# A change to a kernel

A Trainium2 kernel in raw Bass. Each change is traced through the code before it is run; then its result is given, and at the end why.

## The inputs

From the reference program:

~~~python
kernel_name = 'mk_xattn_ffn_d1_seqx_r4_2b2fab'
~~~

The reference program's inputs, by name, type and shape:

~~~text
x: float32 [16, 128, 256]
ctx_1024: float32 [16, 128, 256]
mask_Bx1x1xS2_ik0: int32 [16, 1, 1, 128]
mask_1x1xSxS2_ik0: int32 [1, 1, 128, 128]
L0_xattn_Wq: float32 [256, 256]
L0_xattn_bq: float32 [256]
L0_xattn_Wk: float32 [256, 256]
L0_xattn_bk: float32 [256]
L0_xattn_Wv: float32 [256, 256]
L0_xattn_bv: float32 [256]
L0_ffn_Ws1: float32 [256, 1024]
L0_ffn_bs1: float32 [1024]
L0_ffn_Ws2: float32 [512, 256]
L0_ffn_bs2: float32 [256]
L0_ffn_We1: float32 [12, 256, 1536]
L0_ffn_be1: float32 [12, 1536]
L0_ffn_We2: float32 [12, 768, 256]
L0_ffn_be2: float32 [12, 256]
L0_ffn_Wr: float32 [256, 12]
L0_ffn_br: float32 [12]
~~~

## The kernel

This version passes the check below. Parts that the changes do not touch are left out, as marked.

~~~python
import concourse.bass as bass
from concourse import mybir
P = 128
B, S, D = 16, 128, 256
H, HD = 16, 16
N = B * S
PAIRS = B // 2
E = 12
HR, HS = 3 * D, 2 * D
KC = D // P
TAU = 1.5
EPS = 1e-5
FILL = -1e30
TILES = N // P
SLOTS = (2 * N + (P - 1) * E + (E - 2)) // P
RING = 3
W1R, W2R = KC * 2 * HR, (HR // P) * D
W1S, W2S = KC * 2 * HS, (HS // P) * D
SLOT_W = 2 * (W1R + W2R)
VW = 2 * HD
ROWS = E + 2
BW = 2 * HR + D
SHARED_ROW, V_ROW = E, E + 1
C_ID, C_UP = 0, P
C_LOQ = 2 * P
C_LOB = C_LOQ + 1
C_ROW = C_LOB + 1
C_RANK = C_ROW + 1
C_SLOT = C_RANK + E
C_STEP = C_SLOT + SLOTS
C_ALL = C_STEP + E - 1
def build(nc, x_d, ctx_d, pad_d, sub_d, wq_d, wk_d, wv_d, bq_d, bk_d, bias_d, ws1_d, ws2_d, w1_d,
# ... lines 33 to 35 left out
    ALU, ACT, AX = mybir.AluOpType, mybir.ActivationFunctionType, mybir.AxisListType
    vec, act, pool, pe_ = nc.vector, nc.scalar, nc.gpsimd, nc.tensor
    xn2_dram = nc.dram_tensor("xn2_dram", (N, D), f32, kind="Internal").ap()
    rows_in = nc.dram_tensor("rows_in", (SLOTS * P, D), f32, kind="Internal").ap()
    rows_out = nc.dram_tensor("rows_out", (SLOTS * P, D), f32, kind="Internal").ap()
    at = [((nc.sbuf_base + 63) // 64) * 64]
    def size(shape, dt):
        n = 1
        for k in shape[1:]:
            n *= k
        return n * (2 if dt == bf16 else 4)
    offset_of = {}
    def put(name, shape, dt, where=at):
        t = nc.alloc_sbuf_tensor_at(name, shape, dt, offset=where[0])
        offset_of[name] = where[0]
        where[0] += (size(shape, dt) + 31) // 32 * 32
        return t
# ... lines 53 to 55 left out
    bias_tab = put("bias_tab", [2 * ROWS, BW], f32r)
    ident_b = put("ident_b", [P, P], bf16)
    upper_b = put("upper_b", [P, P], bf16)
    ones_b = put("ones_b", [P, P], bf16)
    sel_v = put("sel_v", [2 * ROWS, P], f32r)
    sel_s = put("sel_s", [2 * ROWS, P], f32r)
    sel_up = put("sel_up", [2 * ROWS, P], f32r)
    sel_down = put("sel_down", [2 * ROWS, P], f32r)
    wr = put("wr", [P, KC, E], f32)
    br = put("br", [P, E], f32)
# ... lines 66 to 78 left out
    rs2 = put("rs2", [P, 2], f32)
    w_top = put("w_top", [P, 2, TILES], f32)
    idx_top = put("idx_top", [P, 2, TILES], i32)
    tab_ring = put("tab_ring", [P, SLOTS], i32)
    tab_need = put("tab_need", [P, SLOTS], i32)
    tab_cum = put("tab_cum", [P, E], i32)
    sel_ind = put("sel_ind", [2 * ROWS, SLOTS], f32)
# ... lines 86 to 89 left out
    work_at = [at[0]]
    xTh = put("xTh", [P, KC, P], f32r)
    xTl = put("xTl", [P, KC, P], f32r)
    gel = [put(f"gel{u}", [P, HR // 2], f32) for u in range(2)]
    hid = [put(f"hid{u}", [P, HR // 2], f32) for u in range(2)]
    hTh = [put(f"hTh{u}", [P, 3, P], f32r) for u in range(2)]
    hTl = [put(f"hTl{u}", [P, 3, P], f32r) for u in range(2)]
    y_row = put("y_row", [P, D], f32)
    own = [at[0]]
    pad_b = put("pad_b", [P, B * S], i32, own)
    mask_b = put("mask_b", [P, B, S], bf16, own)
    xn2p = put("xn2p", [P, 2, D], f32, own)
    cbuf = put("cbuf", [P, 2, D], f32, own)
    assert own[0] <= nc.sbuf_top, own[0] - nc.sbuf_top
    low = [ring_at]
    wqh = put("wqh", [P, KC, 512], f32r, low)
    wql = put("wql", [P, KC, 512], f32r, low)
# ... lines 107 to 142 left out
    rt = [offset_of["pad_b"]]
# ... lines 144 to 146 left out
    pick2 = put("pick2", [P, TILES, E], f32, rt)
    chosen = put("chosen", [P, TILES, E], bf16, rt)
    pos = put("pos", [P, TILES, E], f32, rt)
    top = put("top", [P, 2, TILES], f32, rt)
    best = put("best", [P, TILES], f32, rt)
    ex = put("ex", [P, TILES], f32, rt)
    cnt_i = put("cnt_i", [P, E], i32, rt)
    cnt_s = put("cnt_s", [P, E], i32, rt)
    tiles_e = put("tiles_e", [P, E], f32, rt)
# ... lines 156 to 161 left out
    slot_e = put("slot_e", [P, SLOTS], f32, rt)
    slot_r = put("slot_r", [P, SLOTS], f32, rt)
    assert rt[0] <= nc.sbuf_top
    ga = [ring_at]
    gath = put("gath", [P, TILES, 2, D], f32, ga)
    ident = const[:, C_ID:C_ID + P]
    ps_s = nc.alloc_psum_tensor("ps_s", [P, 4, 512], f32)
    ps_t = nc.alloc_psum_tensor("ps_t", [P, 2, 512], f32)
    ps_o = nc.alloc_psum_tensor("ps_o", [P, 512], f32)
    ps_x = nc.alloc_psum_tensor("ps_x", [P, 512], f32)
    step_bank = [ps_x[:, :], ps_t[:, 1, :]]
    assert len(step_bank) == 2
    def sem(name):
        return nc.alloc_semaphore(name)
# ... lines 176 to 194 left out
    chosen_ready, ranks_ready, tables_ready, rows_ready, scattered, ex_ready, gap_ready = map(sem, (
        "chosen_ready", "ranks_ready", "tables_ready", "rows_ready", "scattered", "ex_ready", "gap_ready"))
    xrow_in, xt_ready, xt_hi, xt_lo = map(sem, ("xrow_in", "xt_ready", "xt_hi", "xt_lo"))
    up_ready = [sem("up_ready0"), sem("up_ready1")]
    gelu_done = [sem("gelu_done0"), sem("gelu_done1")]
    hid_done = [sem("hid_done0"), sem("hid_done1")]
    ht_ready = [sem("ht_ready0"), sem("ht_ready1")]
    ht_hi = [sem("ht_hi0"), sem("ht_hi1")]
    ht_lo = [sem("ht_lo0"), sem("ht_lo1")]
    y_ready, y_done, y_out, sel_up_ready, sel_down_ready = map(sem, (
        "y_ready", "y_done", "y_out", "sel_up_ready", "sel_down_ready"))
    raw1_in, raw2_in, conv_hi, converted = map(sem, ("raw1_in", "raw2_in", "conv_hi", "converted"))
    gathered = [sem(f"gathered{t}") for t in range(TILES)]
    combined, stored = sem("combined"), sem("stored")
    PLAN = [["cT", "xT", "k0"], ["v", "k1"], ["r", "q0"], ["q1", "l"]]
    PROJ = [s for unit in PLAN for s in unit if s not in "rl"]
    HI = [s for s in PROJ if s != "v"]
    def steps(n, first, last):
        return [s for s in PLAN[n] if (s not in "rl" or not first) and (s in "rl" or not last)]
    def before(p, n, k, first, last):
        base = len(PROJ) if first else 9 * p + 5
        return base + sum(len(steps(m, first, last)) for m in range(n)) + k
    def index_of(s, p, first, last):
        n = [s in unit for unit in PLAN].index(True)
        return before(p, n, steps(n, first, last).index(s), first, last)
    def each_pair(eng, body):
        body(0, 0, True, False)
        with eng.Fori(0, (PAIRS - 4) // 2) as i:
            body(i * 2 + 1, 1, False, False)
            body(i * 2 + 2, 0, False, False)
        body(PAIRS - 3, 1, False, False)
        body(PAIRS - 2, 0, False, False)
        body(PAIRS - 1, 1, False, True)
    UNITS = 4 * PAIRS
    ROUTED_IN = 3
    RANKS_AT = 256
    PAIR_STEPS_END = 9 * (PAIRS - 1) + 5 + 2
    block = nc.Block()
    with block:
        @block.sync
        def _(sp):
# ... lines 236 to 241 left out
            sp.dma_start(sub_b[:, :], sub_d).then_inc(mask_in, 16)
            sp.dma_start(pad_b[:, :], pad_d.partition_broadcast(P)).then_inc(mask_in, 16)
            sp.dma_start(x_all[:, 2 * D:].rearrange("p (t d) -> p t d", d=D),
                         x_d[2 * P:, :].rearrange("(t p) d -> p t d", p=P)).then_inc(x_rest_in, 16)
            sp.dma_start(wr[:, :, :], wr_d.rearrange("(c p) n -> p c n", p=P)).then_inc(router_in, 16)
            sp.dma_start(br[:, :], br_d.partition_broadcast(P)).then_inc(router_in, 16)
            def load_ctx(pp):
                sp.dma_start(cbuf[:, :, :], ctx_d[bass.ds(pp * 2 * P, 2 * P), :]
                             .rearrange("(t p) d -> p t d", p=P)).then_inc(ctx_in, 16)
# ... lines 251 to 254 left out
                         ws1_d.rearrange("(c p) n -> p c n", p=P)).then_inc(shared_in, 16)
            sp.dma_start(stage2[:, 0:W2S].rearrange("p (c n) -> p c n", n=D),
                         ws2_d.rearrange("(c p) n -> p c n", p=P)).then_inc(shared_in, 16)
            sp.wait_ge(zero_ready, 1)
            sp.dma_start(rows_in.rearrange("(s p) d -> p s d", p=P),
                         y_row[:, :].rearrange("p (o d) -> p o d", o=1).broadcast_to([P, SLOTS, D])).then_inc(zero_out, 16)
            def save_xn2(q):
                sp.wait_ge(xn2_ready, q + 1)
                sp.dma_start(xn2_all[:, bass.ds(q * 2 * D, 2 * D)], xn2p[:, :, :].rearrange("p t d -> p (t d)")).then_inc(xn2_saved, 16)
                sp.dma_start(xn2_dram[bass.ds(q * 2 * P, 2 * P), :].rearrange("(t p) d -> p t d", p=P),
                             xn2p[:, :, :]).then_inc(xn2_saved, 16)
            def load_row(src, t, s):
                if not (isinstance(t, int) and t == 0):
                    sp.wait_ge(xt_ready, t)
                sp.dma_start(xrow[:, :], src[bass.ds(s * P, P), :]).then_inc(xrow_in, 16)
            def pair(p, par, first, last):
                if not last:
                    sp.wait_ge(xb_ready, index_of("cT", p, first, last) + 1)
                    load_ctx(p + 2)
                if not first:
                    save_xn2(p - 1)
# ... lines 276 to 289 left out
            def store_y(s):
                sp.wait_ge(y_done, TILES + s + 1)
                sp.dma_start(rows_out[bass.ds(s * P, P), :], y_row[:, :]).then_inc(y_out, 16)
            for s in range(3):
                load_row(rows_in, s + TILES, s)
# ... lines 295 to 304 left out
        def _(pe):
            def transposes(dst, src, n):
                for c in range(KC):
                    for b in range(n):
                        last = pe_.transpose(dst[:, (c * n + b) * P:(c * n + b + 1) * P],
                                             src[:, b, c * P:(c + 1) * P], ident)
                return last
# ... lines 312 to 342 left out
            def router(s, q, idx, bank):
                pe.wait_ge(xb_free, idx - (0 if isinstance(idx, int) and idx == PAIR_STEPS_END + 1 else 1))
                ps = step_bank[bank]
                if s == "r":
                    pe.wait_ge(xn2_ready, q + 1)
                    last = transposes(ps, xn2p, 2)
                else:
                    for b in range(2):
                        for c in range(KC):
                            last = pe_.matmul(ps[:, b * E:(b + 1) * E], xn2T[:, c, b * P:(b + 1) * P], wr[:, c, :],
                                              start=c == 0, stop=c == KC - 1)
                last.then_inc(xb_ready, 1)
            def scores(p, par, n):
                b, u = n // 2, n % 2
                U = p * 4 + n
# ... lines 358 to 372 left out
            def prob_transposes(U, n, jj):
                pe.wait_ge(exp_done, U + 1)
                if not (isinstance(U, int) and U == 0 and jj == 0):
                    pe.wait_ge(pt_copied, 2 * U + jj)
                for g in range(4):
                    last = pe_.transpose(ps_t[:, 0, g * P:(g + 1) * P], prob[n % 2][:, jj, g, :], ident)
                last.then_inc(pt_ready, 1)
            def values(U, n, par, batch, jj):
                b, u = n // 2, n % 2
                pe.wait_ge(pt_copied, 2 * U + jj + 1)
                if u == 0 and jj == 0 and not (isinstance(batch, int) and batch == 0):
                    pe.wait_ge(normed, batch)
                for g in range(4):
                    h = 4 * g + 2 * u + jj
                    j = 2 * u + jj
                    last = pe_.matmul(ps_o[32 * j:32 * j + VW, g * P:(g + 1) * P], v_sb[par][:, b, h, :],
                                      probT[:, jj, g, :], start=True, stop=True)
                last.then_inc(pv_done, 1)
            def out_transposes(batch):
                pe.wait_ge(ot_copied, batch + 1)
                for g in range(4):
                    last = pe_.transpose(ps_o[:, g * P:(g + 1) * P], outT[:, g * P:(g + 1) * P], ident)
                last.then_inc(ot_ready, 1)
# ... lines 396 to 418 left out
                    def next_step():
                        if rest:
                            k, st = rest.pop(0)
                            idx, bank = before(p, n, k, first, last), before(par, n, k, first, last) % 2
                            if st in ("r", "l"):
                                router(st, p - 1, idx, bank)
                            else:
                                step(st, p + 1, 1 - par, idx, bank)
# ... lines 427 to 445 left out
            def up(t, s, u, routed, place):
                half_w = (HR if routed else HS) // 2
                w1 = W1R if routed else W1S
                full = 2 * (HR if routed else HS)
                if u == 0:
                    pe.wait_ge(xt_lo, t + 1)
                    if routed:
                        pe.wait_ge(sel_up_ready, s + 1)
                if not (isinstance(t, int) and t == 0):
                    pe.wait_ge(hid_done[u], t)
                for part in range(2):
                    out = ps_s[:, 2 * u + part, 0:half_w]
                    lo_col = part * (full // 2) + u * half_w
                    n = 0
                    for x, off in ((xTh, 0), (xTh, w1), (xTl, 0)):
                        for c in range(KC):
                            a = off + c * full + lo_col
                            pe_.matmul(out, x[:, c, :], weights(place, a, half_w), start=n == 0, stop=False)
                            n += 1
                    sel = sel_up if routed else sel_s
                    last = pe_.matmul(out, sel[:, :], bias_tab[:, lo_col:lo_col + half_w], start=False, stop=True)
                last.then_inc(up_ready[u], 1)
            def weights(place, a, width):
                return ring[:, bass.ds(place, 1), a:a + width].rearrange("p o n -> p (o n)")
            def hid_transposes(t, u, routed):
                nch = (HR if routed else HS) // 2 // P
                pe.wait_ge(hid_done[u], t + 1)
                if not (isinstance(t, int) and t == 0):
                    pe.wait_ge(ht_lo[u], t)
                for c in range(nch):
                    last = pe_.transpose(ps_t[:, u, c * P:(c + 1) * P], hid[u][:, c * P:(c + 1) * P], ident)
                last.then_inc(ht_ready[u], 1)
            def x_transposes(t):
                pe.wait_ge(xrow_in, (t + 1) * 16)
                if not (isinstance(t, int) and t == 0):
                    pe.wait_ge(xt_lo, t)
                for c in range(KC):
                    last = pe_.transpose(ps_x[:, c * P:(c + 1) * P], xrow[:, c * P:(c + 1) * P], ident)
                last.then_inc(xt_ready, 1)
            def down(t, s, routed, place):
                nch = (HR if routed else HS) // 2 // P
                w1 = W1R if routed else W1S
# ... lines 488 to 490 left out
                if routed:
                    pe.wait_ge(sel_down_ready, s + 1)
                if not (isinstance(t, int) and t == 0):
                    pe.wait_ge(y_done, t)
                n = 0
                for u in range(2):
# ... lines 497 to 503 left out
                pe_.matmul(ps_o[:, 0:D], sel[:, :], bias_tab[:, lo_col:lo_col + D], start=False, stop=True)\
                    .then_inc(y_ready, 1)
            def ranks():
                out = ps_x[:, RANKS_AT:RANKS_AT + (TILES + 1) * E]
# ... lines 508 to 522 left out
            x_transposes(0)
            def tile(t, s, routed, place, prev, prev_routed=None, last=False):
                if prev is not None:
                    hid_transposes(t - 1, 0, prev_routed)
                up(t, s, 0, routed, place)
                if prev is not None:
                    hid_transposes(t - 1, 1, prev_routed)
                up(t, s, 1, routed, place)
                if not last:
                    x_transposes(t + 1)
                if prev is not None:
                    down(t - 1, s - 1, prev_routed, prev)
            def ring_place(s):
                return pe.value_load(tab_ring[0:1, bass.ds(s, 1)], min_val=0, max_val=RING - 1)
            def expert_ready(s):
                need = pe.value_load(tab_need[0:1, bass.ds(s, 1)], min_val=2, max_val=E + 1)
                pe.wait_ge(converted, need)
            SH = RING - 1
            TURN = 3
# ... lines 542 to 547 left out
            with pe.Fori(0, (TILES - 1 - ROUTED_IN) // TURN) as i:
                for k in range(TURN):
                    s = i * TURN + (k + 1 + ROUTED_IN)
                    tile(s, s, False, SH, SH, False)
            pe.wait_ge(tables_ready, 1)
            place = ring_place(0)
            expert_ready(0)
            tile(TILES, 0, True, place, SH, False)
            turns = (SLOTS - 2) // TURN
# ... lines 557 to 574 left out
        def _(sc):
            sc.dma_start(const[:, :], const_d).then_inc(const_in, 16)
            sc.dma_start(bias_raw[:, :], bias_d).then_inc(bias_in, 16)
            sc.dma_start(bks[:, :], bk_d).then_inc(misc_in, 16)
            sc.dma_start(bqs[:, :], bq_d).then_inc(misc_in, 16)
            sc.wait_ge(const_in, 16)
            act.activation(ident_b[:, :], ident, ACT.Identity)
            act.activation(upper_b[:, :], const[:, C_UP:C_UP + P], ACT.Identity).then_inc(idents_ready, 1)
            def weights_hi(hi, raw, loaded):
                sc.wait_ge(loaded, 16)
                act.activation(hi[:, :, :], raw[:, :, :], ACT.Identity).then_inc(w_hi, 1)
            def step(s, pp, par, idx, bank):
                ps = step_bank[bank]
                sc.wait_ge(xb_ready, idx + 1)
                if s in ("xT", "cT"):
                    act.activation(aTh[s == "cT"][:, :, :], ps[:, :].rearrange("p (c n) -> p c n", c=KC),
                                   ACT.Identity).then_inc(xb_hi, 1)
                elif s[0] in "qk":
                    for gg in range(2):
# ... lines 594 to 606 left out
            EXP_AT = 1
            def prob_copy(U, jj):
                sc.wait_ge(pt_ready, 2 * U + jj + 1)
                if not (isinstance(U, int) and U == 0):
                    sc.wait_ge(pv_done, 2 * U + jj - 1)
                act.activation(probT[:, jj, :, :], ps_t[:, 0, :].rearrange("p (g t) -> p g t", g=4),
                               ACT.Identity).then_inc(pt_copied, 1)
            def out_copy(batch):
                sc.wait_ge(pv_done, batch * 4 + 4)
                act.activation(outT[:, :], ps_o[:, :], ACT.Identity).then_inc(ot_copied, 1)
            def exp(U, n):
                sc.wait_ge(shifted, U + 1)
                act.activation(prob[n % 2][:, :, :, :], prob[n % 2][:, :, :, :], ACT.Exp, scale=1.0 / HD ** 0.5)\
                    .then_inc(exp_done, 1)
            def router(s, idx, bank):
                if s == "r":
                    ps = step_bank[bank]
                    sc.wait_ge(xb_ready, idx + 1)
                    sc.wait_ge(xb_free, idx)
                    act.activation(xn2T[:, :, :], ps[:, :].rearrange("p (c n) -> p c n", c=KC), ACT.Identity)\
                        .then_inc(xb_free, 1)
            for k, s in enumerate(PROJ):
# ... lines 629 to 633 left out
                if s == "k0":
                    sc.wait_ge(misc_in, 32)
                if s == "q0":
                    sc.wait_ge(consts_ready, 1)
                step(s, 0, 0, k, k % 2)
            def pair(p, par, first, last):
                for n in range(4):
                    U = p * 4 + n - 1
                    rest = list(enumerate(steps(n, first, last)))
                    prev = not (first and n == 0)
                    def next_step():
                        if rest:
                            k, st = rest.pop(0)
                            idx, bank = before(p, n, k, first, last), before(par, n, k, first, last) % 2
                            if st in "rl":
                                router(st, idx, bank)
                            else:
                                step(st, p + 1, 1 - par, idx, bank)
# ... lines 652 to 668 left out
            router("r", PAIR_STEPS_END, PAIR_STEPS_END % 2)
            def gelu(t, u, routed):
                half_w = (HR if routed else HS) // 2
                sc.wait_ge(up_ready[u], t + 1)
                if not (isinstance(t, int) and t == 0):
                    sc.wait_ge(hid_done[u], t)
                act.activation(gel[u][:, 0:half_w], ps_s[:, 2 * u + 1, 0:half_w], ACT.Gelu)\
                    .then_inc(gelu_done[u], 1)
            def hid_hi(t, u, routed):
                nch = (HR if routed else HS) // 2 // P
                sc.wait_ge(ht_ready[u], t + 1)
                if not (isinstance(t, int) and t == 0):
                    sc.wait_ge(y_ready, t)
                act.activation(hTh[u][:, 0:nch, :], ps_t[:, u, 0:nch * P].rearrange("p (c n) -> p c n", c=nch),
                               ACT.Identity).then_inc(ht_hi[u], 1)
            def x_hi(t):
                sc.wait_ge(xt_ready, t + 1)
                if not (isinstance(t, int) and t == 0):
                    sc.wait_ge(up_ready[1], t)
                act.activation(xTh[:, :, :], ps_x[:, 0:D].rearrange("p (c n) -> p c n", c=KC), ACT.Identity)\
                    .then_inc(xt_hi, 1)
            def pick_up(s):
                if not (isinstance(s, int) and s == 0):
                    sc.wait_ge(up_ready[1], s + TILES)
                act.activation(sel_up[:, :], sel_ind[:, bass.ds(s, 1)].broadcast_to([2 * ROWS, P]), ACT.Identity)\
                    .then_inc(sel_up_ready, 1)
            def pick_down(s):
                if not (isinstance(s, int) and s == 0):
                    sc.wait_ge(y_ready, s + TILES)
                act.activation(sel_down[:, :], sel_ind[:, bass.ds(s, 1)].broadcast_to([2 * ROWS, P]), ACT.Identity)\
                    .then_inc(sel_down_ready, 1)
            def tile(t, s, routed, prev_routed=None, last=False):
                if prev_routed is not None:
                    hid_hi(t - 1, 0, prev_routed)
                gelu(t, 0, routed)
                if prev_routed is not None:
                    hid_hi(t - 1, 1, prev_routed)
                    if prev_routed:
                        pick_down(s - 1)
                gelu(t, 1, routed)
                if not last:
                    x_hi(t + 1)
                    if routed:
                        pick_up(s + 1)
            x_hi(0)
            tile(0, 0, False)
            with sc.Fori(1, TILES) as s:
                tile(s, s, False, False)
            sc.wait_ge(tables_ready, 1)
            pick_up(0)
            tile(TILES, 0, True, False)
            with sc.Fori(1, SLOTS - 1) as s:
                tile(s + TILES, s, True, True)
            tile(TILES + SLOTS - 1, SLOTS - 1, True, True, True)
            hid_hi(TILES + SLOTS - 1, 0, True)
            hid_hi(TILES + SLOTS - 1, 1, True)
            pick_down(SLOTS - 1)
            sc.wait_ge(gap_ready, 1)
            act.activation(ex[:, :], ex[:, :], ACT.Exp).then_inc(ex_ready, 1)
        @block.vector
        def _(ve):
            own_steps = [0]
            def chain(ins):
                own_steps[0] += 1
                ins.then_inc(vstep, 1)
                ve.wait_ge(vstep, own_steps[0])
            def ln1_stats(pp):
                for b in range(2):
                    vec.bn_stats(bn1[:, b, :], x_all[:, bass.ds((pp * 2 + b) * D, D)]).then_inc(ln1_bn, 1)
                ve.wait_ge(ln1_bn, pp * 2 + 2)
                vec.memset(tick[:, :], 0.0)
                for b in range(2):
                    last = vec.bn_aggr(mv1[:, b, :], bn1[:, b, :])
                last.then_inc(ln1_var, 1)
            def ln1_apply(pp):
                ve.wait_ge(ln1_rs, pp + 1)
                for b in range(2):
                    last = vec.tensor_scalar(xn1[:, b, :], x_all[:, bass.ds((pp * 2 + b) * D, D)], mv1[:, b, 0:1],
                                             rs1[:, b:b + 1], ALU.subtract, ALU.mult)
                last.then_inc(xn1_ready, 1)
# ... lines 749 to 765 left out
            def weights_lo(lo, raw, hi, n):
                ve.wait_ge(w_hi, n + 1)
                vec.tensor_tensor(lo[:, :, :], raw[:, :, :], hi[:, :, :].bitcast(f32), ALU.subtract).then_inc(w_ready, 1)
# ... lines 769 to 787 left out
            def router(s, q, idx, bank):
                ps = step_bank[bank]
                if s == "l":
                    ve.wait_ge(xb_ready, idx + 1)
                    vec.tensor_tensor(logits[:, bass.ds(q * 2, 2), :], ps[:, 0:2 * E].rearrange("p (t e) -> p t e", e=E),
                                      br[:, :].rearrange("p (o e) -> p o e", o=1).broadcast_to([P, 2, E]), ALU.add)\
                        .then_inc(xb_free, 1)
# ... lines 795 to 837 left out
            def norm(p, b):
                ve.wait_ge(ot_ready, p * 2 + b + 1)
                o = ps_o[:, :].rearrange("p (h d) -> p h d", d=VW)
                vec.reciprocal(rden[:, :], o[:, :, HD]).then_inc(nstep, 1)
                ve.wait_ge(nstep, (p * 2 + b) * 2 + 1)
                vec.tensor_tensor(att[:, :].rearrange("p (h d) -> p h d", d=HD), o[:, :, 0:HD],
                                  rden[:, :].rearrange("p (h o) -> p h o", o=1).broadcast_to([P, H, HD]), ALU.mult)\
                    .then_inc(normed, 1)
# ... lines 846 to 858 left out
            def ln2_apply(q):
                ve.wait_ge(ln2_rs, q + 1)
                if not (isinstance(q, int) and q == 0):
                    ve.wait_ge(xn2_saved, q * 32)
                for b in range(2):
                    last = vec.tensor_scalar(xn2p[:, b, :], x_all[:, bass.ds((q * 2 + b) * D, D)], mv2[:, b, 0:1],
                                             rs2[:, b:b + 1], ALU.subtract, ALU.mult)
                last.then_inc(xn2_ready, 1)
# ... lines 867 to 898 left out
            def over_experts(a):
                return a.rearrange("p (t o) -> p t o", o=1).broadcast_to(three)
            def over_tiles(a):
                return a.rearrange("p (o e) -> p o e", o=1).broadcast_to(wide)
            rank = const[:, C_RANK:C_RANK + E].rearrange("p (o e) -> p o e", o=1).broadcast_to(three)
            def choose(k, pick):
# ... lines 905 to 913 left out
                else:
                    vec.tensor_tensor(ex[:, :], top[:, 1, :], top[:, 0, :], ALU.subtract).then_inc(gap_ready, 1)
                    vec.tensor_tensor(chosen[:, :, :], pick1[:, :, :], pick2[:, :, :], ALU.add).then_inc(chosen_ready, 1)
            def first_rows():
                ve.wait_ge(ranks_ready, 1)
                vec.tensor_copy(rank_sb[:, :], ps_x[:, RANKS_AT:RANKS_AT + (TILES + 1) * E]).then_inc(ranks_copied, 1)
                vec.memset(ones_e[:, :], 1.0)
                ve.wait_ge(ranks_copied, 1)
                chain(vec.tensor_scalar(cnt_i[:, :], rank_sb[:, TILES * E:], float(P - 1), None, ALU.add))
                chain(vec.tensor_scalar(cnt_s[:, :], cnt_i[:, :], 7, None, ALU.logical_shift_right))
                chain(vec.tensor_scalar(tiles_e[:, :], cnt_s[:, :], 1.0, None, ALU.max))
                chain(vec.tensor_tensor_scan(cum_e[:, :], ones_e[:, :], tiles_e[:, :], 0.0, ALU.mult, ALU.add))
                chain(vec.tensor_tensor(base_e[:, :], cum_e[:, :], tiles_e[:, :], ALU.subtract))
                chain(vec.tensor_scalar(base_e[:, :], base_e[:, :], float(P), None, ALU.mult))
            def row_numbers(k, pick):
                if k == 0:
                    chain(vec.tensor_tensor(pos[:, :, :], rank_sb[:, 0:TILES * E].rearrange("p (t e) -> p t e", e=E),
                                            base_e[:, :].rearrange("p (o e) -> p o e", o=1).broadcast_to(three), ALU.add))
                chain(vec.tensor_tensor(eq[:, :, :], pos[:, :, :], pick[:, :, :], ALU.mult))
                chain(vec.tensor_reduce(best[:, :], eq[:, :, :], AX.X, ALU.add))
                last = vec.tensor_copy(idx_top[:, k, :], best[:, :])
                if k == 0:
                    chain(last)
                else:
                    last.then_inc(rows_ready, 1)
            def tile_tables():
                vec.tensor_scalar(tab_cum[:, :], cum_e[:, :], float(TILES), None, ALU.add)
                chain(vec.tensor_tensor(past[:, :, :],
                                        const[:, C_SLOT:C_SLOT + SLOTS].rearrange("p (s o) -> p s o", o=1).broadcast_to(wide),
                                        over_tiles(cum_e[:, 0:E - 1]), ALU.is_ge))
                chain(vec.tensor_reduce(slot_e[:, :], past[:, :, :], AX.X, ALU.add))
                chain(vec.tensor_tensor(past2[:, :, :], past[:, :, :], over_tiles(const[:, C_STEP:C_STEP + E - 1]), ALU.mult))
                chain(vec.tensor_reduce(slot_r[:, :], past2[:, :, :], AX.X, ALU.add))
                vec.tensor_copy(tab_ring[:, :], slot_r[:, :])
                vec.tensor_scalar(tab_need[:, :], slot_e[:, :], 2.0, None, ALU.add)
                vec.tensor_scalar(sel_ind[:, :], slot_e[0:2 * ROWS, :], const[0:2 * ROWS, C_ROW:C_ROW + 1], None,
                                  ALU.is_equal).then_inc(tables_ready, 1)
            def choice_weights():
                ve.wait_ge(ex_ready, 1)
                chain(vec.tensor_scalar(top[:, 0, :], ex[:, :], 1.0, None, ALU.add))
                chain(vec.reciprocal(w_top[:, 0, :], top[:, 0, :]))
                chain(vec.tensor_tensor(w_top[:, 1, :], w_top[:, 0, :], ex[:, :], ALU.mult))
            def gate(t, u, routed):
                half_w = (HR if routed else HS) // 2
                ve.wait_ge(gelu_done[u], t + 1)
                if not (isinstance(t, int) and t == 0):
                    ve.wait_ge(ht_ready[u], t)
                vec.tensor_tensor(hid[u][:, 0:half_w], ps_s[:, 2 * u, 0:half_w], gel[u][:, 0:half_w], ALU.mult)\
                    .then_inc(hid_done[u], 1)
            def hid_lo(t, u, routed):
                nch = (HR if routed else HS) // 2 // P
                ve.wait_ge(ht_hi[u], t + 1)
                vec.tensor_tensor(hTl[u][:, 0:nch, :], ps_t[:, u, 0:nch * P].rearrange("p (c n) -> p c n", c=nch),
                                  hTh[u][:, 0:nch, :].bitcast(f32), ALU.subtract).then_inc(ht_lo[u], 1)
            def x_lo(t):
                ve.wait_ge(xt_hi, t + 1)
                vec.tensor_tensor(xTl[:, :, :], ps_x[:, 0:D].rearrange("p (c n) -> p c n", c=KC),
                                  xTh[:, :, :].bitcast(f32), ALU.subtract).then_inc(xt_lo, 1)
            def y_copy(t, s, routed):
                ve.wait_ge(y_ready, t + 1)
                if routed:
                    if not (isinstance(s, int) and s == 0):
                        ve.wait_ge(y_out, 16 * s)
                    vec.tensor_copy(y_row[:, :], ps_o[:, 0:D]).then_inc(y_done, 1)
                else:
                    a = x_all[:, bass.ds(s * D, D)]
                    vec.tensor_tensor(a, ps_o[:, 0:D], a, ALU.add).then_inc(y_done, 1)
            def tile(t, s, routed, prev_routed=None, last=False):
                if prev_routed is not None:
                    hid_lo(t - 1, 0, prev_routed)
                gate(t, 0, routed)
                if prev_routed is not None:
                    hid_lo(t - 1, 1, prev_routed)
                gate(t, 1, routed)
                if not last:
                    x_lo(t + 1)
                if prev_routed is not None:
                    y_copy(t - 1, s - 1 if routed == prev_routed else TILES - 1, prev_routed)
            x_lo(0)
            tile(0, 0, False)
            ve.wait_ge(xb_free, PAIR_STEPS_END + 2)
            choose(0, pick1)
# ... lines 996 to 1004 left out
            tile_tables()
            with ve.Fori(ROUTED_IN + 3, TILES) as s:
                tile(s, s, False, False)
            tile(TILES, 0, True, False)
            with ve.Fori(1, SLOTS - 1) as s:
                tile(s + TILES, s, True, True)
            tile(TILES + SLOTS - 1, SLOTS - 1, True, True, True)
# ... lines 1012 to 1023 left out
        def _(gp):
            def rstd(var_sem, out_sem, mv, ve_t, rs_t, q, step_sem):
                gp.wait_ge(var_sem, q + 1)
                pool.tensor_tensor(ve_t[:, :], mv[:, :, 1], eps[:, :], ALU.add).then_inc(step_sem, 1)
                gp.wait_ge(step_sem, q + 1)
                pool.tensor_tensor(rs_t[:, :], ve_t[:, :], half[:, :], ALU.pow).then_inc(out_sem, 1)
            def convert(src, hi_ap, lo_ap, count):
                pool.tensor_scalar(hi_ap, src, 1.0, 0.0, ALU.mult, ALU.add).then_inc(conv_hi, 1)
                gp.wait_ge(conv_hi, count)
                return pool.tensor_tensor(lo_ap, src, hi_ap.bitcast(f32), ALU.subtract)
            gp.wait_ge(setup_ready, 1)
            rstd(ln1_var, ln1_rs, mv1, ve1, rs1, 0, pstep)
            rstd(ln1_var, ln1_rs, mv1, ve1, rs1, 1, pstep)
            gp.wait_ge(shared_in, 32)
            SH = RING - 1
            convert(stage1[:, 0:W1S], ring[:, SH, 0:W1S], ring[:, SH, W1S:2 * W1S], 1)
            convert(stage2[:, 0:W2S], ring[:, SH, 2 * W1S:2 * W1S + W2S],
                    ring[:, SH, 2 * W1S + W2S:2 * W1S + 2 * W2S], 2).then_inc(converted, 1)
            def load_raw1(e):
                gp.dma_start(stage1[:, :].rearrange("p (c n) -> p c n", c=KC),
                             w1_d[e, :, :].rearrange("(c p) n -> p c n", p=P)).then_inc(raw1_in, 16)
            def load_raw2(e):
                gp.dma_start(stage2[:, :].rearrange("p (c n) -> p c n", n=D),
                             w2_d[e, :, :].rearrange("(c p) n -> p c n", p=P)).then_inc(raw2_in, 16)
            gp.wait_ge(converted, 1)
            load_raw1(0)
            load_raw2(0)
            def pair(p, par, first, last):
                if not first:
                    rstd(ln2_var, ln2_rs, mv2, ve2, rs2, p - 1, pstep2)
                if not last and not (isinstance(p, int) and p + 2 >= PAIRS):
                    rstd(ln1_var, ln1_rs, mv1, ve1, rs1, p + 2, pstep)
            each_pair(gp, pair)
            rstd(ln2_var, ln2_rs, mv2, ve2, rs2, PAIRS - 1, pstep2)
            def expert(e):
                r = e % RING
                gp.wait_ge(raw1_in, 16 * (e + 1))
                convert(stage1[:, :], ring[:, r, 0:W1R], ring[:, r, W1R:2 * W1R], 2 * e + 3).then_inc(pconv, 1)
                gp.wait_ge(pconv, e + 1)
                if e + 1 < E:
                    load_raw1(e + 1)
                gp.wait_ge(raw2_in, 16 * (e + 1))
                convert(stage2[:, :], ring[:, r, 2 * W1R:2 * W1R + W2R], ring[:, r, 2 * W1R + W2R:], 2 * e + 4)\
                    .then_inc(converted, 1)
                gp.wait_ge(converted, e + 2)
                if e + 1 < E:
                    load_raw2(e + 1)
            gp.wait_ge(pv_done, 2 * UNITS)
            gp.wait_ge(normed, B)
            gp.wait_ge(xb_free, PAIR_STEPS_END + 2)
            expert(0)
            gp.wait_ge(rows_ready, 1)
            gp.wait_ge(zero_out, 16)
            gp.wait_ge(xn2_saved, 32 * PAIRS)
            for t in range(TILES):
                for k in range(2):
                    gp.indirect_dma_start(
                        out=rows_in, out_offset=bass.IndirectOffsetOnAxis(ap=idx_top[:, k, t:t + 1], axis=0),
                        in_=xn2_all[:, t * D:(t + 1) * D], in_offset=None).then_inc(scattered, 16)
            expert(1)
            gp.wait_ge(tables_ready, 1)
            for e in range(2, E):
                if e == 2:
                    gp.wait_ge(y_done, TILES)
                else:
                    done = gp.value_load(tab_cum[0:1, e - RING:e - RING + 1], min_val=1, max_val=SLOTS + TILES)
                    gp.wait_ge(y_done, done)
                    pool.tensor_tensor(ptick[:, :], half[:, 0:1], half[:, 0:1], ALU.add)
                expert(e)
            gp.wait_ge(y_done, TILES + SLOTS)
            gp.wait_ge(y_out, 16 * SLOTS)
            for t in range(TILES):
                for k in range(2):
# ... lines 1097 to 1100 left out
def kernel(**inputs):
# ... lines 1102 to 1105 left out
    def arr(name):
        return np.ascontiguousarray(inputs[name])
    def heads(w):
        v = w.reshape(w.shape[:-1] + (4, 4, 1, HD))
        return np.ascontiguousarray(np.broadcast_to(v, w.shape[:-1] + (4, 4, 2, HD)))
# ... lines 1111 to 1115 left out
    bias = np.zeros((2, ROWS, BW), np.float32)
# ... lines 1117 to 1139 left out
    args = [nc.dram_tensor(f"in_{n}", a.shape, mybir.dt.from_np(a.dtype), kind="ExternalInput").ap()
            for n, a in arrays.items()]
    out = nc.dram_tensor("out_0", (N, D), mybir.dt.float32, kind="ExternalOutput").ap()
# ... lines 1143 to 1146 left out
~~~

## The check

Each version is built for the chip and then run in the instruction-level simulator with its race detector on. The run must end, and the outputs must be finite and agree with the reference within bounds. A version can fail by a data race, a semaphore race, a deadlock, NaN or inf, wrong values, a read of memory that it has not written, or a refusal by the build. The simulator fills memory that was never written with NaN and refuses most reads of bytes that still belong to an earlier tile.

## Change 1, to the kernel above

~~~diff
--- before.py
+++ after.py
@@ -59,7 +59,6 @@
     ones_b = put("ones_b", [P, P], bf16)
     sel_v = put("sel_v", [2 * ROWS, P], f32r)
     sel_s = put("sel_s", [2 * ROWS, P], f32r)
-    sel_up = put("sel_up", [2 * ROWS, P], f32r)
     sel_down = put("sel_down", [2 * ROWS, P], f32r)
     wr = put("wr", [P, KC, E], f32)
     br = put("br", [P, E], f32)
@@ -79,6 +78,8 @@
     rs2 = put("rs2", [P, 2], f32)
     w_top = put("w_top", [P, 2, TILES], f32)
     idx_top = put("idx_top", [P, 2, TILES], i32)
+    top = put("top", [P, 2, TILES], f32)
+    ex = put("ex", [P, TILES], f32)
     tab_ring = put("tab_ring", [P, SLOTS], i32)
     tab_need = put("tab_need", [P, SLOTS], i32)
     tab_cum = put("tab_cum", [P, E], i32)
@@ -90,8 +91,7 @@
     work_at = [at[0]]
     xTh = put("xTh", [P, KC, P], f32r)
     xTl = put("xTl", [P, KC, P], f32r)
-    gel = [put(f"gel{u}", [P, HR // 2], f32) for u in range(2)]
-    hid = [put(f"hid{u}", [P, HR // 2], f32) for u in range(2)]
+    ag = [put(f"ag{u}", [P, 2, HR // 2], f32) for u in range(2)]
     hTh = [put(f"hTh{u}", [P, 3, P], f32r) for u in range(2)]
     hTl = [put(f"hTl{u}", [P, 3, P], f32r) for u in range(2)]
     y_row = put("y_row", [P, D], f32)
@@ -100,6 +100,7 @@
     mask_b = put("mask_b", [P, B, S], bf16, own)
     xn2p = put("xn2p", [P, 2, D], f32, own)
     cbuf = put("cbuf", [P, 2, D], f32, own)
+    up_bias_s = put("up_bias_s", [P, 2, HS], f32, own)
     assert own[0] <= nc.sbuf_top, own[0] - nc.sbuf_top
     low = [ring_at]
     wqh = put("wqh", [P, KC, 512], f32r, low)
@@ -147,9 +148,7 @@
     pick2 = put("pick2", [P, TILES, E], f32, rt)
     chosen = put("chosen", [P, TILES, E], bf16, rt)
     pos = put("pos", [P, TILES, E], f32, rt)
-    top = put("top", [P, 2, TILES], f32, rt)
     best = put("best", [P, TILES], f32, rt)
-    ex = put("ex", [P, TILES], f32, rt)
     cnt_i = put("cnt_i", [P, E], i32, rt)
     cnt_s = put("cnt_s", [P, E], i32, rt)
     tiles_e = put("tiles_e", [P, E], f32, rt)
@@ -162,6 +161,10 @@
     slot_e = put("slot_e", [P, SLOTS], f32, rt)
     slot_r = put("slot_r", [P, SLOTS], f32, rt)
     assert rt[0] <= nc.sbuf_top
+    assert rt[0] <= offset_of["up_bias_s"]
+    ub = [offset_of["pad_b"]]
+    up_bias = put("up_bias", [P, RING, 2, HR], f32, ub)
+    assert ub[0] <= nc.sbuf_top and offset_of["up_bias_s"] >= offset_of["up_bias"] + 2 * 2 * HR * 4
     ga = [ring_at]
     gath = put("gath", [P, TILES, 2, D], f32, ga)
     ident = const[:, C_ID:C_ID + P]
@@ -196,13 +199,15 @@
         "chosen_ready", "ranks_ready", "tables_ready", "rows_ready", "scattered", "ex_ready", "gap_ready"))
     xrow_in, xt_ready, xt_hi, xt_lo = map(sem, ("xrow_in", "xt_ready", "xt_hi", "xt_lo"))
     up_ready = [sem("up_ready0"), sem("up_ready1")]
+    up_copied = [sem("up_copied0"), sem("up_copied1")]
+    first_bias_in, up_bias_in = sem("first_bias_in"), sem("up_bias_in")
     gelu_done = [sem("gelu_done0"), sem("gelu_done1")]
     hid_done = [sem("hid_done0"), sem("hid_done1")]
     ht_ready = [sem("ht_ready0"), sem("ht_ready1")]
     ht_hi = [sem("ht_hi0"), sem("ht_hi1")]
     ht_lo = [sem("ht_lo0"), sem("ht_lo1")]
-    y_ready, y_done, y_out, sel_up_ready, sel_down_ready = map(sem, (
-        "y_ready", "y_done", "y_out", "sel_up_ready", "sel_down_ready"))
+    y_ready, y_done, y_out, shared_bias_in, sel_down_ready = map(sem, (
+        "y_ready", "y_done", "y_out", "shared_bias_in", "sel_down_ready"))
     raw1_in, raw2_in, conv_hi, converted = map(sem, ("raw1_in", "raw2_in", "conv_hi", "converted"))
     gathered = [sem(f"gathered{t}") for t in range(TILES)]
     combined, stored = sem("combined"), sem("stored")
@@ -255,6 +260,8 @@
                          ws1_d.rearrange("(c p) n -> p c n", p=P)).then_inc(shared_in, 16)
             sp.dma_start(stage2[:, 0:W2S].rearrange("p (c n) -> p c n", n=D),
                          ws2_d.rearrange("(c p) n -> p c n", p=P)).then_inc(shared_in, 16)
+            sp.dma_start(up_bias_s[:, :, :].rearrange("p a n -> p (a n)"),
+                         bias_d[SHARED_ROW, 0:2 * HS].partition_broadcast(P)).then_inc(shared_bias_in, 16)
             sp.wait_ge(zero_ready, 1)
             sp.dma_start(rows_in.rearrange("(s p) d -> p s d", p=P),
                          y_row[:, :].rearrange("p (o d) -> p o d", o=1).broadcast_to([P, SLOTS, D])).then_inc(zero_out, 16)
@@ -449,10 +456,8 @@
                 full = 2 * (HR if routed else HS)
                 if u == 0:
                     pe.wait_ge(xt_lo, t + 1)
-                    if routed:
-                        pe.wait_ge(sel_up_ready, s + 1)
                 if not (isinstance(t, int) and t == 0):
-                    pe.wait_ge(hid_done[u], t)
+                    pe.wait_ge(up_copied[u], t)
                 for part in range(2):
                     out = ps_s[:, 2 * u + part, 0:half_w]
                     lo_col = part * (full // 2) + u * half_w
@@ -460,10 +465,8 @@
                     for x, off in ((xTh, 0), (xTh, w1), (xTl, 0)):
                         for c in range(KC):
                             a = off + c * full + lo_col
-                            pe_.matmul(out, x[:, c, :], weights(place, a, half_w), start=n == 0, stop=False)
+                            last = pe_.matmul(out, x[:, c, :], weights(place, a, half_w), start=n == 0, stop=n == 5)
                             n += 1
-                    sel = sel_up if routed else sel_s
-                    last = pe_.matmul(out, sel[:, :], bias_tab[:, lo_col:lo_col + half_w], start=False, stop=True)
                 last.then_inc(up_ready[u], 1)
             def weights(place, a, width):
                 return ring[:, bass.ds(place, 1), a:a + width].rearrange("p o n -> p (o n)")
@@ -473,7 +476,7 @@
                 if not (isinstance(t, int) and t == 0):
                     pe.wait_ge(ht_lo[u], t)
                 for c in range(nch):
-                    last = pe_.transpose(ps_t[:, u, c * P:(c + 1) * P], hid[u][:, c * P:(c + 1) * P], ident)
+                    last = pe_.transpose(ps_t[:, u, c * P:(c + 1) * P], ag[u][:, 0, c * P:(c + 1) * P], ident)
                 last.then_inc(ht_ready[u], 1)
             def x_transposes(t):
                 pe.wait_ge(xrow_in, (t + 1) * 16)
@@ -550,6 +553,7 @@
                     s = i * TURN + (k + 1 + ROUTED_IN)
                     tile(s, s, False, SH, SH, False)
             pe.wait_ge(tables_ready, 1)
+            pe.wait_ge(first_bias_in, 16)
             place = ring_place(0)
             expert_ready(0)
             tile(TILES, 0, True, place, SH, False)
@@ -669,11 +673,8 @@
             router("r", PAIR_STEPS_END, PAIR_STEPS_END % 2)
             def gelu(t, u, routed):
                 half_w = (HR if routed else HS) // 2
-                sc.wait_ge(up_ready[u], t + 1)
-                if not (isinstance(t, int) and t == 0):
-                    sc.wait_ge(hid_done[u], t)
-                act.activation(gel[u][:, 0:half_w], ps_s[:, 2 * u + 1, 0:half_w], ACT.Gelu)\
-                    .then_inc(gelu_done[u], 1)
+                sc.wait_ge(up_copied[u], t + 1)
+                act.activation(ag[u][:, 1, 0:half_w], ag[u][:, 1, 0:half_w], ACT.Gelu).then_inc(gelu_done[u], 1)
             def hid_hi(t, u, routed):
                 nch = (HR if routed else HS) // 2 // P
                 sc.wait_ge(ht_ready[u], t + 1)
@@ -687,11 +688,6 @@
                     sc.wait_ge(up_ready[1], t)
                 act.activation(xTh[:, :, :], ps_x[:, 0:D].rearrange("p (c n) -> p c n", c=KC), ACT.Identity)\
                     .then_inc(xt_hi, 1)
-            def pick_up(s):
-                if not (isinstance(s, int) and s == 0):
-                    sc.wait_ge(up_ready[1], s + TILES)
-                act.activation(sel_up[:, :], sel_ind[:, bass.ds(s, 1)].broadcast_to([2 * ROWS, P]), ACT.Identity)\
-                    .then_inc(sel_up_ready, 1)
             def pick_down(s):
                 if not (isinstance(s, int) and s == 0):
                     sc.wait_ge(y_ready, s + TILES)
@@ -700,23 +696,19 @@
             def tile(t, s, routed, prev_routed=None, last=False):
                 if prev_routed is not None:
                     hid_hi(t - 1, 0, prev_routed)
-                gelu(t, 0, routed)
-                if prev_routed is not None:
                     hid_hi(t - 1, 1, prev_routed)
                     if prev_routed:
                         pick_down(s - 1)
-                gelu(t, 1, routed)
+                gelu(t, 0, routed)
                 if not last:
                     x_hi(t + 1)
-                    if routed:
-                        pick_up(s + 1)
+                gelu(t, 1, routed)
             x_hi(0)
             tile(0, 0, False)
             with sc.Fori(1, TILES) as s:
                 tile(s, s, False, False)
+            tile(TILES, 0, True, False)
             sc.wait_ge(tables_ready, 1)
-            pick_up(0)
-            tile(TILES, 0, True, False)
             with sc.Fori(1, SLOTS - 1) as s:
                 tile(s + TILES, s, True, True)
             tile(TILES + SLOTS - 1, SLOTS - 1, True, True, True)
@@ -953,12 +945,22 @@
                 chain(vec.tensor_scalar(top[:, 0, :], ex[:, :], 1.0, None, ALU.add))
                 chain(vec.reciprocal(w_top[:, 0, :], top[:, 0, :]))
                 chain(vec.tensor_tensor(w_top[:, 1, :], w_top[:, 0, :], ex[:, :], ALU.mult))
+            def add_bias(t, u, routed, place):
+                half_w = (HR if routed else HS) // 2
+                cols = slice(u * half_w, (u + 1) * half_w)
+                if routed:
+                    bias = up_bias[:, bass.ds(place, 1), :, cols].rearrange("p o a n -> p (o a) n")
+                else:
+                    bias = up_bias_s[:, :, cols]
+                ve.wait_ge(up_ready[u], t + 1)
+                if not (isinstance(t, int) and t == 0):
+                    ve.wait_ge(ht_ready[u], t)
+                vec.tensor_tensor(ag[u][:, :, 0:half_w], ps_s[:, 2 * u:2 * u + 2, 0:half_w], bias, ALU.add)\
+                    .then_inc(up_copied[u], 1)
             def gate(t, u, routed):
                 half_w = (HR if routed else HS) // 2
                 ve.wait_ge(gelu_done[u], t + 1)
-                if not (isinstance(t, int) and t == 0):
-                    ve.wait_ge(ht_ready[u], t)
-                vec.tensor_tensor(hid[u][:, 0:half_w], ps_s[:, 2 * u, 0:half_w], gel[u][:, 0:half_w], ALU.mult)\
+                vec.tensor_tensor(ag[u][:, 0, 0:half_w], ag[u][:, 0, 0:half_w], ag[u][:, 1, 0:half_w], ALU.mult)\
                     .then_inc(hid_done[u], 1)
             def hid_lo(t, u, routed):
                 nch = (HR if routed else HS) // 2 // P
@@ -979,16 +981,22 @@
                     a = x_all[:, bass.ds(s * D, D)]
                     vec.tensor_tensor(a, ps_o[:, 0:D], a, ALU.add).then_inc(y_done, 1)
             def tile(t, s, routed, prev_routed=None, last=False):
+                place = None
+                if routed:
+                    place = ve.value_load(tab_ring[0:1, bass.ds(s, 1)], min_val=0, max_val=RING - 1)
                 if prev_routed is not None:
                     hid_lo(t - 1, 0, prev_routed)
-                gate(t, 0, routed)
+                add_bias(t, 0, routed, place)
                 if prev_routed is not None:
                     hid_lo(t - 1, 1, prev_routed)
-                gate(t, 1, routed)
+                gate(t, 0, routed)
                 if not last:
                     x_lo(t + 1)
+                add_bias(t, 1, routed, place)
+                gate(t, 1, routed)
                 if prev_routed is not None:
                     y_copy(t - 1, s - 1 if routed == prev_routed else TILES - 1, prev_routed)
+            ve.wait_ge(shared_bias_in, 16)
             x_lo(0)
             tile(0, 0, False)
             ve.wait_ge(xb_free, PAIR_STEPS_END + 2)
@@ -1005,6 +1013,7 @@
             tile_tables()
             with ve.Fori(ROUTED_IN + 3, TILES) as s:
                 tile(s, s, False, False)
+            ve.wait_ge(tables_ready, 1)
             tile(TILES, 0, True, False)
             with ve.Fori(1, SLOTS - 1) as s:
                 tile(s + TILES, s, True, True)
@@ -1055,14 +1064,22 @@
                     rstd(ln1_var, ln1_rs, mv1, ve1, rs1, p + 2, pstep)
             each_pair(gp, pair)
             rstd(ln2_var, ln2_rs, mv2, ve2, rs2, PAIRS - 1, pstep2)
+            def load_up_bias(e):
+                gp.dma_start(up_bias[:, e % RING, :, :].rearrange("p a n -> p (a n)"),
+                             bias_d[e, 0:2 * HR].partition_broadcast(P))\
+                    .then_inc(up_bias_in if e else first_bias_in, 16)
             def expert(e):
                 r = e % RING
+                if e > 0:
+                    load_up_bias(e)
                 gp.wait_ge(raw1_in, 16 * (e + 1))
                 convert(stage1[:, :], ring[:, r, 0:W1R], ring[:, r, W1R:2 * W1R], 2 * e + 3).then_inc(pconv, 1)
                 gp.wait_ge(pconv, e + 1)
                 if e + 1 < E:
                     load_raw1(e + 1)
                 gp.wait_ge(raw2_in, 16 * (e + 1))
+                if e > 0:
+                    gp.wait_ge(up_bias_in, 16 * e)
                 convert(stage2[:, :], ring[:, r, 2 * W1R:2 * W1R + W2R], ring[:, r, 2 * W1R + W2R:], 2 * e + 4)\
                     .then_inc(converted, 1)
                 gp.wait_ge(converted, e + 2)
@@ -1080,8 +1097,9 @@
                     gp.indirect_dma_start(
                         out=rows_in, out_offset=bass.IndirectOffsetOnAxis(ap=idx_top[:, k, t:t + 1], axis=0),
                         in_=xn2_all[:, t * D:(t + 1) * D], in_offset=None).then_inc(scattered, 16)
+            gp.wait_ge(tables_ready, 1)
+            load_up_bias(0)
             expert(1)
-            gp.wait_ge(tables_ready, 1)
             for e in range(2, E):
                 if e == 2:
                     gp.wait_ge(y_done, TILES)
~~~

### Trace

1. The hunks, in order.
- `sel_up` goes (512 B). `top` and `ex` leave the `rt` scratch for permanent space (192 B).
- `gel` and `hid` become `ag[u]` `[P, 2, 384]`. `up_bias_s` is added at the end of `own`, and `up_bias` `[P, 3, 2, 768]` overlays `pad_b` onward.
- New semaphores: `up_copied[2]`, `first_bias_in`, `up_bias_in`, `shared_bias_in`. `sel_up_ready` goes.
- SP loads `up_bias_s`.
- PE `up` loses its bias matmul and the `sel_up_ready` wait, and waits `up_copied` instead of `hid_done`. It waits `first_bias_in` before the first routed tile.
- ACT runs gelu in place on `ag`, loses `pick_up`, and reorders `tile`. Its `tables_ready` wait moves after tile 16.
- DVE gains `add_bias`, a `value_load`, a `shared_bias_in` wait and a `tables_ready` wait.
- Pool gains `load_up_bias`, and its `tables_ready` wait moves before `expert(1)`.

2. Overlay bytes, relative to `pad_b`.
- `pad_b` is 0..8192, `mask_b` ..12288, `xn2p` ..14336, `cbuf` ..16384, `up_bias_s` 16384..20480.
- One `up_bias` slot is 2*768*4 = 6144 B: slot 0 is 0..6144, slot 1 is ..12288, slot 2 is ..18432.
- Slots 0 and 1 therefore cover the routing scratch. Slot 2 covers `xn2p`, `cbuf` and half of `up_bias_s`. The new assert needs 16384 >= 12288, which holds.
- `assert rt[0] <= offset_of["up_bias_s"]`: the printed scratch is `[16,12]` arrays of 768 B, two arrays of 43*11*4 = 1892 B and small ones. That is well below 16384.
- `own` grows by 4096 and the permanent part shrinks by 320. The full total cannot be formed because put lines are left out. The ring is 110592 B, and the pieces printed or implied come near, but not visibly over, the 208 KiB usable.

3. Does load 0 or load 1 overwrite live routing scratch? Pool does `gp.wait_ge(tables_ready, 1)` and then `load_up_bias(0)`. `tables_ready` is incremented by the last instruction of `tile_tables`, the `sel_ind` write. The earlier DVE readers of `slot_e` and `slot_r` precede it in that queue, which the Trainium skill's PSUM page calls strict FIFO. PE's read of `chosen` ends in `ranks_ready`, which DVE waited on. The only late users, `ex` (ACT Exp at the end) and `top` (`choice_weights`), were moved out of `rt`. No printed scratch reader remains after `tables_ready`.

4. Does slot 2 overwrite `up_bias_s` while it is still read? Expert 2 starts with `gp.wait_ge(y_done, TILES)`. The 16th increment is `y_copy(15)` in DVE's tile 16, after every `add_bias` of tiles 0..15. `xn2p` is free by `xn2_saved >= 256` and the final `xb_free` wait. `cbuf` readers are far behind.

5. Slot reuse. Expert 3 writes slot 0 after `y_done >= tab_cum[0]` = 16 + tiles of expert 0. Each tile's `y_copy` follows its two `add_bias` reads on DVE and is also reached through `hid_done`, the transposes and `down`. Expert 11 waits `tab_cum[8]` the same way. Closed.

6. Who fills the bias before `add_bias`?
- Tile 0: `ve.wait_ge(shared_bias_in, 16)`, one DMA, incremented by 16.
- Tile 16: the chain is `first_bias_in` 16, PE `up`, `up_ready`, DVE.
- Expert e >= 1: Pool waits `up_bias_in >= 16*e` before the second convert raises `converted` to e+2, and PE waits `need = e + 2`. Only one `up_bias_in` load is in flight, since load e+1 is issued after that wait, so the DMA page's shared-semaphore warning does not apply. Load 0 has its own semaphore.

7. Is the selected slot right? `place` comes from `tab_ring`, the same entry PE uses for the ring, and `r = e % RING` serves both buffers. `ve.wait_ge(tables_ready, 1)` stands before the first DVE `value_load`.

8. Columns. The old matmul used `lo_col = part * HR + u * half_w` (routed) or `part * HS + ...`. The new bias is `[:, part, u*half_w:(u+1)*half_w]` from a row flattened as (2, HR) or (2, HS). The columns are the same. The table has `2 * ROWS` rows, and the new load takes only row e of the first half. Could the second half carry needed value? The host lines that fill it are left out; a hi/lo split would cost only a rounding of the bias, and a duplicated row costs nothing. Not settled, but small on what is printed.

9. Operand legality. `add_bias` has one PSUM input `[P, 2, half_w]` spanning banks 2u and 2u+1, one SBUF input and an SBUF output, all fp32 and all starting at partition 0. The PSUM page allows one PSUM tensor input to VectorE. The rearrange `p o a n -> p (o a) n` merges strides 1536 and 768 with o of size 1. `stop=n == 5` is the sixth of 3*2 matmuls.

10. `ag` hazards.
- `add_bias(t,u)` overwrites both halves after `ht_ready[u] >= t`. That implies `gate(t-1)` finished and gelu before it.
- `gelu` waits `up_copied >= t+1`.
- `gate` reads half 0, written by its own engine. The VectorE page warns that this needs a semaphore; `gelu_done >= t+1` follows ACT's wait on `up_copied`, so the write has completed.
- PE rewrites `ps_s` after `up_copied[u] >= t`. ACT no longer reads `ps_s`, so one reader suffices for the bank.

11. Deadlock, middle tile t.
- PE: ht(t-1,0), up(t,0), ht(t-1,1), up(t,1), x_transposes(t+1), down(t-1).
- ACT: hid_hi 0, hid_hi 1, pick_down, gelu 0, x_hi, gelu 1.
- DVE: hid_lo 0, add 0, hid_lo 1, gate 0, x_lo, add 1, gate 1, y_copy.
- up(t,0) and up(t,1) need only `up_copied >= t`, from the previous trip. hid_hi 1 needs ht(t-1,1), behind up(t,0), which needs nothing from this trip's DVE. gelu 0 needs add 0, which needs hid_lo 0 and up 0. x_hi needs `xt_ready >= t+2` and `up_ready[1] >= t+1`, both from PE without this trip's DVE gates. x_lo, add 1, gelu 1 and gate 1 follow. down needs both hid_lo and pick_down, and y_copy is last.
- First trip: no prev calls. Last: `x_transposes`, `x_hi` and `x_lo` are skipped on PE, ACT and DVE and the tail remains.
- `pick_down(0)` runs in tile 17, after ACT's moved `tables_ready` wait. Tile 16 uses no table on ACT.

12. Could Pool's earlier `tables_ready` wait close a cycle? DVE reaches `tile_tables` after early shared tiles, which need only `converted` for the shared weights; nothing there needs expert 1. PE's `first_bias_in` needs Pool's earlier queue (`expert(0)`, the scatters) and the tables, none of which needs a routed tile. No cycle.

13. `ps_x` bank between `ranks` and `x_hi`: the new ACT order puts x_hi(t+1) after gelu(t,0), which needs DVE's add of that tile, so ACT is held more tightly than before. PE's side lies in left-out lines and keeps its trip dependence (`up_copied[1] >= t` for `hid_done[1] >= t`).

14. Forecast: no fault found. The riskiest new access is the slot 2 load over `up_bias_s`, closed by `gp.wait_ge(y_done, TILES)`. The remaining doubts are the SBUF total and the unseen second half of the bias table.

Verdict before the run: it passes the check (chance of passing: 82 in 100).

### Result

The version passed the check.

## Why change 1 passed

A near version failed with a semaphore race:

~~~text
SemaphoreRace: PE (I-2563) waits for semaphore $167 up_bias_in >= 16, which can be met by Pool (I-6396) (incremented it to 16) and also by Pool (I-6397) (incremented it to 32): on hardware the wait may pass after either.
~~~

From that version to this one:

~~~diff
--- before.py
+++ after.py
@@ -201,5 +201,5 @@
     up_ready = [sem("up_ready0"), sem("up_ready1")]
     up_copied = [sem("up_copied0"), sem("up_copied1")]
-    up_bias_in = sem("up_bias_in")
+    first_bias_in, up_bias_in = sem("first_bias_in"), sem("up_bias_in")
     gelu_done = [sem("gelu_done0"), sem("gelu_done1")]
     hid_done = [sem("hid_done0"), sem("hid_done1")]
@@ -554,5 +554,5 @@
                     tile(s, s, False, SH, SH, False)
             pe.wait_ge(tables_ready, 1)
-            pe.wait_ge(up_bias_in, 16)
+            pe.wait_ge(first_bias_in, 16)
             place = ring_place(0)
             expert_ready(0)
@@ -1067,5 +1067,6 @@
             def load_up_bias(e):
                 gp.dma_start(up_bias[:, e % RING, :, :].rearrange("p a n -> p (a n)"),
-                             bias_d[e, 0:2 * HR].partition_broadcast(P)).then_inc(up_bias_in, 16)
+                             bias_d[e, 0:2 * HR].partition_broadcast(P))\
+                    .then_inc(up_bias_in if e else first_bias_in, 16)
             def expert(e):
                 r = e % RING
@@ -1079,5 +1080,5 @@
                 gp.wait_ge(raw2_in, 16 * (e + 1))
                 if e > 0:
-                    gp.wait_ge(up_bias_in, 16 * (e + 1))
+                    gp.wait_ge(up_bias_in, 16 * e)
                 convert(stage2[:, :], ring[:, r, 2 * W1R:2 * W1R + W2R], ring[:, r, 2 * W1R + W2R:], 2 * e + 4)\
                     .then_inc(converted, 1)
~~~

The place most easily broken is the arrival of the first bias slot. `load_up_bias(0)` and, in `expert(1)`, `load_up_bias(1)` are issued by Pool with no wait between them, so two DMAs are in flight at once. PE must know that slot 0 has landed before the first routed `up`, after which DVE's `add_bias` reads it.

In the near version both loads raised `up_bias_in`, and PE ran `pe.wait_ge(up_bias_in, 16)`. The message says this wait can be met by I-6396 (to 16) and also by I-6397 (to 32), likely loads 0 and 1. The Trainium skill's DMA page gives the chip reason: engines finish independently, so two in-flight DMAs on one semaphore can fill the count before the first has fully landed.

The passing version keeps it right with `.then_inc(up_bias_in if e else first_bias_in, 16)` and `pe.wait_ge(first_bias_in, 16)`: only load 0 raises that semaphore. Loads 1 to 11 share `up_bias_in`, but each `expert(e)` waits `gp.wait_ge(up_bias_in, 16 * e)` before the next load is issued, so one is in flight at a time. The deciding rule is in the message, supported by that page.

The trace in hindsight. The forecast was right. Step 6 decided it: "Load 0 has its own semaphore", with one `up_bias_in` load in flight.

Step 2 does not prove "Slots 0 and 1 therefore cover the routing scratch": slots 0 and 1 end at 12288, and with puts left out the end of the scratch cannot be formed; only the assert's bound of 16384 is shown. It also calls printed two arrays of 1892 B, `past` and `past2`, whose puts are left out, and `chosen`, in bf16, is 384 B and not 768 B. Step 3's conclusion does not depend on it. Step 11 is false in "need only `up_copied >= t`": `up(t, 0)` also runs `pe.wait_ge(xt_lo, t + 1)`, which `x_lo(t)` meets in the previous trip, so its conclusion stands.

The result settles the SBUF total, for the build, and the second half of the bias table, within the check's bounds. Steps 2, 8 and 13 rested on left-out lines, as did step 3 for the readers of `chosen` in `ranks`.

To carry over. When a change adds several DMA loads with one consumer waiting for the first, check whether a second load on the same semaphore can be issued with no order after that wait and none after the first load's increments.
